# Transposes of the recurrent state on TensorE issued as float32r through aliased SBUF tensors

A Trainium2 kernel in raw Bass, reviewed for correctness before it was run.

## The reference

~~~python
import numpy as np
import jax
import jax.numpy as jnp
def _softmax(x, axis=-1):
    return jax.nn.softmax(x, axis=axis)
def _gelu(x):
    return jax.nn.gelu(x, approximate=True)
def _silu(x):
    return jax.nn.silu(x)
def _sigmoid(x):
    return jax.nn.sigmoid(x)
def _layernorm(x, axis=-1, eps=1e-05):
    m = jnp.mean(x, axis=axis, keepdims=True)
    v = jnp.var(x, axis=axis, keepdims=True)
    return (x - m) / jnp.sqrt(v + eps)
def _scatter_add(tgt, idx, src, axis=0):
    return tgt.at[idx].add(src)
def _segment_sum(src, seg, n):
    return jax.ops.segment_sum(src, seg, n)
kernel_name = 'mk_adj_resnorm_d4_adj_r2_2fde83'
def setup_inputs(seed: int=0):
    np.random.seed(seed)
    _w = jnp.asarray
    def _rec_inputs():
        import jax
        import jax.numpy as jnp
        _gk = jax.random.key(seed)
        x = 7.22e-05 + 1 * jax.random.normal(jax.random.fold_in(_gk, 1), (16, 512, 128), jnp.float32)
        _a = jax.random.bernoulli(jax.random.fold_in(_gk, 2), 0.00390625, (512, 512))
        _a = jnp.logical_or(_a, jnp.eye(512, dtype=bool))
        _af = _a.astype(jnp.float32)
        _af = _af * jax.random.uniform(jax.random.fold_in(_gk, 3), (512, 512), jnp.float32, 0.05, 1)
        adj = _af
        return (x, adj)
    x, adj = _rec_inputs()
    def _L0_gnn_setup():
        import jax, jax.numpy as jnp
        import numpy as np
        B, N, F_IN, F_OUT = (8, 4096, 128, 128)
        EPS = 1e-12
        key = jax.random.key(seed)
        k1, k2, k3, k4 = jax.random.split(key, 4)
        x = jax.random.normal(k1, (B, N, F_IN), dtype=jnp.float32)
        adj = jax.random.uniform(k2, (N, N), dtype=jnp.float32)
        weight = jax.random.normal(k3, (F_IN, F_OUT), dtype=jnp.float32) * 0.05
        bias = jax.random.normal(k4, (F_OUT,), dtype=jnp.float32) * 0.05
        return {'x': x, 'adj': adj, 'weight': weight, 'bias': bias}
    _L0_gnn_all = _L0_gnn_setup()
    _L0_gnn_in = {k: v for k, v in _L0_gnn_all.items() if k in ('weight', 'bias')}
    del _L0_gnn_all
    def _L1_gnn_setup():
        import jax, jax.numpy as jnp
        import numpy as np
        B, N, D = (32, 512, 128)
        TIME_STEP = 5
        key = jax.random.key(seed)
        ks = jax.random.split(key, 12)
        s2 = 1.0 / np.sqrt(2 * D)
        s1 = 1.0 / np.sqrt(D)
        return {'input': jax.random.normal(ks[0], (B, N, D), jnp.float32), 'in_matrix': jax.random.uniform(ks[1], (N, N), jnp.float32), 'out_matrix': jax.random.uniform(ks[2], (N, N), jnp.float32), 'w3_w': jax.random.normal(ks[3], (D, 2 * D), jnp.float32) * s2, 'w3_b': jnp.zeros((D,), jnp.float32), 'u3_w': jax.random.normal(ks[4], (D, D), jnp.float32) * s1, 'u3_b': jnp.zeros((D,), jnp.float32), 'w4_w': jax.random.normal(ks[5], (D, 2 * D), jnp.float32) * s2, 'w4_b': jnp.zeros((D,), jnp.float32), 'w5_w': jax.random.normal(ks[6], (D, 2 * D), jnp.float32) * s2, 'w5_b': jnp.zeros((D,), jnp.float32), 'u5_w': jax.random.normal(ks[7], (D, D), jnp.float32) * s1, 'u5_b': jnp.zeros((D,), jnp.float32), 'time_step': TIME_STEP}
    _L1_gnn_all = _L1_gnn_setup()
    _L1_gnn_in = {k: v for k, v in _L1_gnn_all.items() if k in ('w3_w', 'w3_b', 'u3_w', 'u3_b', 'w4_w', 'w4_b', 'w5_w', 'w5_b', 'u5_w', 'u5_b')}
    del _L1_gnn_all
    def _L2_gnn_setup():
        import jax, jax.numpy as jnp
        import numpy as np
        B, N, C_IN, C_OUT = (8, 1024, 128, 128)
        key = jax.random.key(seed)
        k1, k2, k3 = jax.random.split(key, 3)
        x = jax.random.normal(k1, (B, N, C_IN), dtype=jnp.float32)
        adj = jax.random.uniform(k2, (N, N), dtype=jnp.float32)
        W = jax.random.normal(k3, (C_OUT, C_IN), dtype=jnp.float32) * (1.0 / np.sqrt(C_IN))
        b = jnp.zeros((C_OUT,), dtype=jnp.float32)
        return {'x': x, 'adj': adj, 'W': W, 'b': b}
    _L2_gnn_all = _L2_gnn_setup()
    _L2_gnn_in = {k: v for k, v in _L2_gnn_all.items() if k in ('W', 'b')}
    del _L2_gnn_all
    def _L3_gnn_setup():
        import jax, jax.numpy as jnp
        import numpy as np
        NEG = -9000000000000000.0
        key = jax.random.key(seed)
        k1, k2, k3, k4 = jax.random.split(key, 4)
        B, N, F_in, F_out, MAX_E = (8192, 16, 128, 128, 128)
        inp = jax.random.normal(k1, (B, N, F_in), dtype=jnp.float32)
        adj = jax.random.uniform(k2, (N, N), dtype=jnp.float32)
        limit = 1.414 * np.sqrt(6.0 / (F_in + F_out))
        W = jax.random.uniform(k3, (2, F_in, F_out), dtype=jnp.float32, minval=-limit, maxval=limit)
        e = jnp.ones((1, MAX_E), dtype=jnp.float32)
        stdv = 1.0 / np.sqrt(F_out)
        bias = jax.random.uniform(k4, (F_out,), dtype=jnp.float32, minval=-stdv, maxval=stdv)
        return {'input': inp, 'adj': adj, 'W': W, 'e': e, 'bias': bias}
    _L3_gnn_all = _L3_gnn_setup()
    _L3_gnn_in = {k: v for k, v in _L3_gnn_all.items() if k in ('W', 'e', 'bias')}
    del _L3_gnn_all
    return {'x': x, 'adj': adj, 'L0_gnn_weight': _L0_gnn_in['weight'], 'L0_gnn_bias': _L0_gnn_in['bias'], 'L1_gnn_w3_w': _L1_gnn_in['w3_w'], 'L1_gnn_w3_b': _L1_gnn_in['w3_b'], 'L1_gnn_u3_w': _L1_gnn_in['u3_w'], 'L1_gnn_u3_b': _L1_gnn_in['u3_b'], 'L1_gnn_w4_w': _L1_gnn_in['w4_w'], 'L1_gnn_w4_b': _L1_gnn_in['w4_b'], 'L1_gnn_w5_w': _L1_gnn_in['w5_w'], 'L1_gnn_w5_b': _L1_gnn_in['w5_b'], 'L1_gnn_u5_w': _L1_gnn_in['u5_w'], 'L1_gnn_u5_b': _L1_gnn_in['u5_b'], 'L2_gnn_W': _L2_gnn_in['W'], 'L2_gnn_b': _L2_gnn_in['b'], 'L3_gnn_W': _L3_gnn_in['W'], 'L3_gnn_e': _L3_gnn_in['e'], 'L3_gnn_bias': _L3_gnn_in['bias']}
def reference(x, adj, L0_gnn_weight, L0_gnn_bias, L1_gnn_w3_w, L1_gnn_w3_b, L1_gnn_u3_w, L1_gnn_u3_b, L1_gnn_w4_w, L1_gnn_w4_b, L1_gnn_w5_w, L1_gnn_w5_b, L1_gnn_u5_w, L1_gnn_u5_b, L2_gnn_W, L2_gnn_b, L3_gnn_W, L3_gnn_e, L3_gnn_bias):
    import jax
    import jax.numpy as jnp
    def _L0_gnn_ref(x, adj, weight, bias):
        import jax, jax.numpy as jnp
        import numpy as np
        B, N, F_IN, F_OUT = (8, 4096, 128, 128)
        EPS = 1e-12
        y = jnp.einsum('nm,bmf->bnf', adj, x)
        y = y + x
        y = jnp.einsum('bnf,fo->bno', y, weight) + bias
        norm = jnp.sqrt(jnp.sum(y * y, axis=2, keepdims=True))
        y = y / jnp.maximum(norm, EPS)
        return y
    def _L1_gnn_ref(input, in_matrix, out_matrix, w3_w, w3_b, u3_w, u3_b, w4_w, w4_b, w5_w, w5_b, u5_w, u5_b, time_step):
        import jax, jax.numpy as jnp
        import numpy as np
        B, N, D = (32, 512, 128)
        TIME_STEP = 5
        def step(h, _):
            m_in = jnp.einsum('nm,bmd->bnd', in_matrix, h)
            m_out = jnp.einsum('nm,bmd->bnd', out_matrix, h)
            av = jnp.concatenate([m_in, m_out], axis=-1)
            u3 = h @ u3_w.T + u3_b
            z = jax.nn.sigmoid(av @ w3_w.T + w3_b + u3)
            r = jax.nn.sigmoid(av @ w4_w.T + w4_b + u3)
            hv = jnp.tanh(av @ w5_w.T + w5_b + (r * h @ u5_w.T + u5_b))
            h = (1.0 - z) * h + z * hv
            return (h, None)
        h, _ = jax.lax.scan(step, input, None, length=time_step)
        return h
    def _L2_gnn_ref(x, adj, W, b):
        import jax, jax.numpy as jnp
        import numpy as np
        B, N, C_IN, C_OUT = (8, 1024, 128, 128)
        n = x.shape[1]
        A_hat = adj + jnp.eye(n, dtype=adj.dtype)
        d = jnp.sum(A_hat, axis=-1) ** (-0.5)
        A_norm = d[:, None] * A_hat * d[None, :]
        out = jnp.einsum('nm,bmc->bnc', A_norm, x)
        out = jnp.einsum('bnc,oc->bno', out, W) + b
        return out
    def _L3_gnn_ref(input, adj, W, e, bias):
        import jax, jax.numpy as jnp
        import numpy as np
        NEG = -9000000000000000.0
        h0 = jnp.einsum('bnf,fg->bng', input, W[0])
        h1 = jnp.einsum('bnf,fg->bng', input, W[1])
        m = adj > 0
        idx = jnp.cumsum(m.reshape(-1).astype(jnp.int32)) - 1
        vals = e[0][idx].reshape(adj.shape)
        A = jnp.where(m, vals, jnp.float32(NEG))
        A = jax.nn.softmax(A, axis=1)
        M = jnp.eye(adj.shape[0], dtype=A.dtype)
        out = jnp.einsum('ij,bjg->big', A * M, h0) + jnp.einsum('ij,bjg->big', A * (1.0 - M), h1)
        return out + bias[None, None, :]
    x = _layernorm(x + _L0_gnn_ref(x, adj, L0_gnn_weight, L0_gnn_bias), axis=-1)
    x = _layernorm(x + _L1_gnn_ref(x, adj, adj, L1_gnn_w3_w, L1_gnn_w3_b, L1_gnn_u3_w, L1_gnn_u3_b, L1_gnn_w4_w, L1_gnn_w4_b, L1_gnn_w5_w, L1_gnn_w5_b, L1_gnn_u5_w, L1_gnn_u5_b, 5), axis=-1)
    x = _layernorm(x + _L2_gnn_ref(x, adj, L2_gnn_W, L2_gnn_b), axis=-1)
    x = _layernorm(x + _L3_gnn_ref(x, adj, L3_gnn_W, L3_gnn_e, L3_gnn_bias), axis=-1)
    return x
_drawn_inputs = setup_inputs
def setup_inputs(seed=0):
    import zlib
    import numpy as np
    out = dict(_drawn_inputs(seed))
    spreads = {'L1_gnn_w3_b': (0.0, 0.33),
     'L1_gnn_u3_b': (0.0, 0.295),
     'L1_gnn_w4_b': (0.0, 0.8),
     'L1_gnn_w5_b': (0.0, 0.1),
     'L1_gnn_u5_b': (0.0, 0.1),
     'L2_gnn_b': (0.0, 0.1),
     'L3_gnn_e': (1.0, 0.6)}
    factors = {'L0_gnn_bias': 7.12}
    for name, (base, spread) in spreads.items():
        noise = np.random.default_rng([zlib.crc32(name.encode()), seed]).standard_normal(out[name].shape)
        drawn = base * np.exp(spread * noise) if base else spread * noise
        out[name] = jnp.asarray(drawn.astype(out[name].dtype))
    for name, factor in factors.items():
        out[name] = (out[name] * factor).astype(out[name].dtype)
    return out
~~~

## The kernel before

This version passed the check below.

Parts that the change does not touch are left out, as marked.

~~~python
from contextlib import ExitStack
import concourse.bass as bass
from concourse import mybir
P = 128
B, N, D = 16, 512, 128
T = N // P
STEPS = 5
EPS_NORM, EPS_LN = 1e-12, 1e-5
NEG = -9000000000000000.0
LOWEST = -3.0e38
COUNT_CAP = 200.0
F32 = mybir.dt.float32
F32R = mybir.dt.float32r
BF16 = mybir.dt.bfloat16
I32 = mybir.dt.int32
ALU = mybir.AluOpType
ACT = mybir.ActivationFunctionType
L0, L2, L3 = 0, STEPS + 1, STEPS + 2
UNITS = B * (STEPS + 3)
LAST = B * STEPS
AFTER = B * (STEPS + 1)
LOOP_FROM = 3 * B
LOOPS = STEPS - 3
STATE_LAG = 4
LAGS = {"turn": (0, 0, 0, 0), "add": (2, 1, None, None), "stats": (2, 1, 1, 1), "norm": (4, 3, 2, 2), "split": (5, 4, 3, None),
        "cross": (5, None, 10, None), "back": (6, None, 11, None)}
RING = 8
SLOTS = UNITS + 1 + LAGS["norm"][3] + 1
def stage(u):
    return u // B
def is_step(u):
    return B <= u < AFTER
def is_inner(u):
    return B <= u < LAST
def turn_lag(u):
    if is_inner(u):
        return STATE_LAG
    return 2 if stage(u) == L0 else STATE_LAG + (u - LAST) * 2 // 5 if is_step(u) else 1
def lag(what, u):
    if what == "add" and B - 2 <= u < B:
        return 1
    return LAGS[what][0 if stage(u) == L0 else 1 if is_step(u) else stage(u) - L2 + 2]
NORMED = sorted((u for u in range(UNITS) if not is_inner(u)), key=lambda u: (u + turn_lag(u), -u))
SPLIT = [u for u in NORMED if stage(u) != L3]
def norms_at(s, what):
    return [u for u in NORMED if lag(what, u) is not None and u + turn_lag(u) + lag(what, u) == s]
def by_dve(n):
    return T // 2 if stage(n) == L0 else T if n == UNITS - 1 else 0
SHARED = [u for u in NORMED if by_dve(u)]
ADJ_AT = 9
BEFORE_AT = 2
OWNER_AT = 3
SUM_AT = 3
WEIGHTS_AT = 13
CHOSEN_AT = [B + 8 + 3 * k for k in range(T)]
LATE_AT = [at + 2 for at in CHOSEN_AT]
VALUE_AT = [at + 2 for at in CHOSEN_AT]
SCALE_AT = VALUE_AT[-1] + 3
L2_AT = SCALE_AT + 3
assert L2_AT + T < LOOP_FROM
EXP_AT = AFTER + 3
INV_AT = EXP_AT + T
WEIGH_AT = INV_AT + 1
DIAGONAL_AT = INV_AT + 2
MIX_AT = WEIGH_AT + 2
def turns_at(s):
    found = []
    if is_inner(s - STATE_LAG):
        found.append(("state", s - STATE_LAG))
    if s == ADJ_AT:
        found.append(("adj", 0))
    if MIX_AT <= s < MIX_AT + T:
        found.append(("mix", s - MIX_AT))
    found += [("back", u) for u in norms_at(s, "cross")]
    if s == BEFORE_AT:
        found.append(("before", 0))
    if s == OWNER_AT:
        found.append(("owner", 0))
    if WEIGHTS_AT <= s < WEIGHTS_AT + 2:
        found.append(("weights", s - WEIGHTS_AT))
    if s in CHOSEN_AT:
        found.append(("chosen", CHOSEN_AT.index(s)))
    if s in VALUE_AT:
        found.append(("value", VALUE_AT.index(s)))
    if L2_AT <= s < L2_AT + T:
        found.append(("l2", s - L2_AT))
    if s == DIAGONAL_AT:
        found.append(("diagonal", 0))
    found += [("result", u) for u in norms_at(s, "turn") if is_step(u)]
    return found
TURNS = [x for s in range(SLOTS) for x in turns_at(s)]
TURN_NO = {x: i for i, x in enumerate(TURNS)}
def read_by_act(turn):
    return turn[0] == "back" and stage(turn[1]) == L0
def reads(k):
    return sum(read_by_act(x) == read_by_act(TURNS[k]) for x in TURNS[:k + 1])
def nth(order, u):
    return order.index(u) + 1
def flat(v):
    return v.rearrange("p a n -> p (a n)")
def graph_layers(nc, x, adj, w0, b0, w3, b3, u3, ub3, w4, b4, w5, b5, u5, ub5, w2, b2, wl3, e, bl3, mix_dram, out):
    with ExitStack() as ctx:
        def sb(name, shape, dt=F32):
            return ctx.enter_context(nc.sbuf_tensor(name, shape, dt))
        def sem(name):
            return ctx.enter_context(nc.semaphore(name))
        def bank(name):
            return ctx.enter_context(nc.psum_tensor(name, [P, N], F32))
        res = sb("res", [P, B, T, D])
        nat_hi = sb("nat_hi", [P, B, T, D], F32R)
        nat_lo = sb("nat_lo", [P, B, T, D], F32R)
        feat = sb("feat", [P, B, N])
        adj_hi = sb("adj_hi", [P, T, N], F32R)
        adj_lo = sb("adj_lo", [P, T, N], F32R)
        with nc.sbuf_tensor("mix", [P, T, N], F32) as mix:
            pass
        eye_hi = sb("eye_hi", [P, T, N], F32R)
        with nc.sbuf_tensor("chosen", [P, T, N], F32R) as chosen:
            pass
        with ExitStack() as again:
            _, diag_d = (again.enter_context(nc.sbuf_tensor(n, [P, w], F32)) for n, w in (("above_diag_d", (T - 1) * N), ("diag_d", N)))
        eye_lo = sb("eye_lo", [P, T, N], F32R)
        later = sb("later", [P, T, N])
        with nc.sbuf_tensor("rows", [P, T, N], F32) as rows:
            pass
        with ExitStack() as again:
            diag_m, diag_row = (again.enter_context(nc.sbuf_tensor(n, [P, N], F32)) for n in ("diag_m", "diag_row"))
        feat_hi, feat_lo, reset_hi, reset_lo = (sb(n, [P, N], F32R) for n in ("feat_hi", "feat_lo", "reset_hi", "reset_lo"))
        agg_hi = sb("agg_hi", [P, 2, N], F32R)
        with nc.sbuf_tensor("agg_all", [P, 2, N], F32) as agg_all:
            pass
        agg_lo = sb("agg_lo", [P, 2, N], F32R)
        gate_r = sb("gate_r", [P, 2, N])
        gate_z = sb("gate_z", [P, 2, N])
        cand = sb("cand", [P, 2, N])
        W_R, W_ZR, W_H, U_GATE, U_CAND = range(5)
        w_hi = sb("w_hi", [P, 5, D], F32R)
        w_lo = sb("w_lo", [P, 5, D], F32R)
        W_L0, W_L2, W_L3, W_SELF = range(4)
        with ExitStack() as again:
            _, owner_hi, owner_lo = (again.enter_context(nc.sbuf_tensor(n, [P, w * P], t))
                                     for n, w, t in (("above_owner", 2, F32), ("owner_hi", 1, F32R), ("owner_lo", 1, F32R)))
        w_all = sb("w_all", [P, 4, D])
        owner_b = sb("owner_b", [P, P], BF16)
        C_L2, C_L3 = range(2)
        bias_parts = sb("bias_parts", [P, D], F32R)
        bias_rows = sb("bias_rows", [P, 2, D])
        pick = sb("pick", [P, P], F32R)
        ident = sb("ident", [P, P])
        ones = sb("ones", [P, P])
        B_R, B_Z, B_H = range(3)
        bias = sb("bias", [P, 3])
        neg = sb("neg", [P, 1])
        cap = sb("cap", [P, 1])
        half = sb("half", [P, T])
        length = sb("length", [P, 4, T])
        stats = sb("stats", [P, 4, T, 6])
        mean_var = sb("mean_var", [P, RING, T, 2])
        rstd = sb("rstd", [P, RING, T])
        shift = sb("shift", [P, RING, T])
        e_last = sb("e_last", [P, 1])
        row_sum, row_d, row_max, exp_sum, exp_inv, diag = (sb(n, [P, T]) for n in
                                                          ("row_sum", "row_d", "row_max", "exp_sum", "exp_inv", "diag"))
        before, upto = (gate_r[:, 1, i:i + 1] for i in range(2))
        kcol_int = gate_r[:, 1, 4:5].bitcast(I32)
        kcol, e_col = sb("kcol", [P, 1]), sb("e_col", [P, 1])
        ranks = flat(later[:, :, :]).bitcast(BF16)
        count, mask = ranks[:, 0:T * N], ranks[:, T * N:2 * T * N]
        late = mask
        kk_int = feat[:, 12, 0:P].bitcast(I32)
        kk = feat[:, 12, P:2 * P]
        owner = feat[:, 13, 0:P]
        tri = feat[:, 14, 0:P // 2].bitcast(BF16)
        raw = flat(gate_z[:, :, :])
        RAW_W3, RAW_W4, RAW_W5, RAW_U3, RAW_U5 = 0, 2 * D, 4 * D, 6 * D, 7 * D
        bias_in = gate_r[:, 0, 0:D]
        raw2 = cand[:, 0, 2 * D:3 * D]
        bias_raw = cand[:, 0, 3 * D:3 * D + 5]
        folded = cand[:, 1, 0:3 * D].rearrange("p (a d) -> p a d", a=3)
        agg_ps = [bank(f"agg_ps{i}") for i in range(2)]
        gate_ps = [bank(f"gate_ps{i}") for i in range(2)]
        cand_ps = [bank(f"cand_ps{i}") for i in range(2)]
        turn_ps = [bank(f"turn_ps{i}") for i in range(2)]
        prep_ps = agg_ps + gate_ps
        layer_ps = gate_ps + cand_ps
        first_in, param_in, last_in, stored = sem("first_in"), sem("param_in"), sem("last_in"), sem("stored")
        adj_in = [sem(f"adj_in{t}") for t in range(T)]
        x_in = [sem(f"x_in{b}") for b in range(B)]
        const_made, consts = sem("const_made"), 6
        pick_made, bias_hi_made, bias_made = sem("pick_made"), sem("bias_hi_made"), sem("bias_made")
        chain_dve, chain_pool = sem("chain_dve"), sem("chain_pool")
        ident_made, eye_turned = sem("ident_made"), sem("eye_turned")
        eye_hi_made, eye_lo_made = sem("eye_hi_made"), sem("eye_lo_made")
        folded_made, w_hi_made = sem("folded_made"), sem("w_hi_made")
        adj_copied, adj_hi_made = sem("adj_copied"), sem("adj_hi_made")
        row_sum_made, row_d_made, diag_d_made = sem("row_sum_made"), sem("row_d_made"), sem("diag_d_made")
        rows_again, rows_scaled = sem("rows_again"), sem("rows_scaled")
        mask_made, neg_made, counted, owner_made = sem("mask_made"), sem("neg_made"), sem("counted"), sem("owner_made")
        owner_t_made, late_made, late_added = sem("owner_t_made"), sem("late_made"), sem("late_added")
        max_made, exp_made, mix_made = sem("max_made"), sem("exp_made"), sem("mix_made")
        diag_exp_made, exp_inv_made = sem("diag_exp_made"), sem("exp_inv_made")
        count_made, diag_apart, diag_in, diag_m_made = sem("count_made"), sem("diag_apart"), sem("diag_in"), sem("diag_m_made")
        mix_stored, mix_loaded = sem("mix_stored"), sem("mix_loaded")
        x_hi_made, x_lo_made = sem("x_hi_made"), sem("x_lo_made")
        agg_done, agg_hi_made, agg_lo_made = sem("agg_done"), sem("agg_hi_made"), sem("agg_lo_made")
        gate_done = sem("gate_done")
        z_done, cand_done = sem("z_done"), sem("cand_done")
        feat_hi_made, feat_lo_made = sem("feat_hi_made"), sem("feat_lo_made")
        r_made = sem("r_made")
        reset_made, reset_hi_made, reset_lo_made = sem("reset_made"), sem("reset_hi_made"), sem("reset_lo_made")
        z_made, cand_made = sem("z_made"), sem("cand_made")
        diff_made, move_made, state_made = sem("diff_made"), sem("move_made"), sem("state_made")
        turned = sem("turned")
        turn_read, turn_read_act, rows_read = sem("turn_read"), sem("turn_read_act"), sem("rows_read")
        state_hi_made = sem("state_hi_made")
        squared, length_made, shift_made = sem("squared"), sem("length_made"), sem("shift_made")
        seeded = sem("seeded")
        statted, aggregated = sem("statted"), sem("aggregated")
        rstd_made = sem("rstd_made")
        normed, normed_act = sem("normed"), sem("normed_act")
        split_hi_made, split_lo_made = sem("split_hi_made"), sem("split_lo_made")
        l2_hi_made, mix_hi_made = sem("l2_hi_made"), sem("mix_hi_made")
        def sums(n):
            return res[:, n % B, :, :] if n < AFTER else layer_ps[n % 4][:, :].rearrange("p (t d) -> p t d", t=T)
        def wait_normed(eng, u):
            if by_dve(u):
                eng.wait_ge(normed, nth(SHARED, u))
            if by_dve(u) < T:
                eng.wait_ge(normed_act, nth(NORMED, u))
        def run(eng, slot):
            for s in range(LOOP_FROM):
                slot(s, lambda v: v)
            with eng.Fori(0, LOOPS * B, B) as done:
                for s in range(LOOP_FROM, LOOP_FROM + B):
                    slot(s, lambda v: v + done)
            for s in range(LOOP_FROM + LOOPS * B, SLOTS):
                slot(s, lambda v: v)
        block = ctx.enter_context(nc.Block())
        @block.sync
        def _(sp):
            def col(v):
                return v.rearrange("(d o) -> d o", o=1)
            def row(v):
                return v.rearrange("(o d) -> o d", o=1)
            def load_x(b):
                sp.dma_start(res[:, b, :, :], x[b].rearrange("(p t) d -> p t d", t=T)).then_inc(x_in[b], 16)
            for t in range(T):
                sp.dma_start(rows[:, t, :], adj.rearrange("(p t) m -> t p m", t=T)[t]).then_inc(adj_in[t], 16)
            load_x(0)
            sp.dma_start(w_all[:, W_L0, :], w0).then_inc(first_in, 16)
            sp.dma_start(bias_in, row(b0).to_broadcast([P, D])).then_inc(first_in, 16)
            for b in range(1, 4):
                load_x(b)
            for src, at in ((w3, RAW_W3), (w4, RAW_W4), (w5, RAW_W5)):
                sp.dma_start(raw[:, at:at + 2 * D], src).then_inc(param_in, 16)
            sp.dma_start(raw[:, RAW_U3:RAW_U3 + D], u3).then_inc(param_in, 16)
            sp.dma_start(raw[:, RAW_U5:RAW_U5 + D], u5).then_inc(param_in, 16)
            load_x(4)
            sp.dma_start(raw2, w2).then_inc(param_in, 16)
            for b, at in ((b2, C_L2), (bl3, C_L3)):
                sp.dma_start(bias_rows[:, at, :], row(b).to_broadcast([P, D])).then_inc(param_in, 16)
            for i, v in enumerate((b3, b4, b5, ub3, ub5)):
                sp.dma_start(bias_raw[:, i:i + 1], col(v)).then_inc(param_in, 16)
            sp.dma_start(e_col[:, :], e.rearrange("o k -> k o")).then_inc(param_in, 16)
            sp.dma_start(e_last[:, :], e[0:1, P - 1:P].to_broadcast([P, 1])).then_inc(param_in, 16)
            for b in range(5, B):
                load_x(b)
            sp.wait_ge(eye_lo_made, T)
            sp.dma_start(adj_hi[:, :, :].bitcast(F32), eye_hi[:, :, :].bitcast(F32)).then_inc(adj_copied, 16)
            sp.dma_start(adj_lo[:, :, :].bitcast(F32), eye_lo[:, :, :].bitcast(F32)).then_inc(adj_copied, 16)
            sp.wait_ge(late_added, T)
            sp.dma_start(later[:, :, :], adj.rearrange("(p t) m -> p t m", t=T)).then_inc(rows_again, 16)
            sp.wait_ge(max_made, T)
            sp.dma_start(mix_dram.rearrange("(p t) m -> p t m", t=T), mix[:, :, :]).then_inc(mix_stored, 16)
            sp.dma_start(w_all[:, W_SELF, :], wl3[0]).then_inc(last_in, 16)
            sp.dma_start(w_all[:, W_L3, :], wl3[1]).then_inc(last_in, 16)
            sp.wait_ge(mix_stored, 16)
            sp.wait_ge(turn_read, reads(TURN_NO["l2", T - 1]))
            sp.dma_start(later[:, :, :], mix_dram.rearrange("(p t) m -> p t m", t=T)).then_inc(mix_loaded, 16)
            sp.dma_start(diag[:, :], mix_dram.rearrange("n m -> (n m)")[0:N * N:N + 1]
                         .rearrange("(p t) -> p t", t=T), allow_slow_non_contiguous=True).then_inc(diag_in, 16)
            for u in range(UNITS - B, UNITS):
                wait_normed(sp, u)
                sp.dma_start(out[u % B].rearrange("(p t) d -> p t d", t=T), res[:, u % B, :, :]).then_inc(stored, 16)
            sp.wait_ge(stored, 16 * B)
        PARAMS = 15 * 16
        @block.scalar
        def _(act):
# ... lines 289 to 310 left out
            def slot(s, ahead):
# ... lines 312 to 322 left out
                for n in norms_at(s, "back"):
                    if stage(n) == L0:
                        k = TURN_NO["back", n]
                        act.wait_ge(turned, k + 1)
                        act.activation(feat[:, n, :], turn_ps[k % 2][:, :], ACT.Copy).then_inc(turn_read_act, 1)
                for n in norms_at(s, "norm"):
                    if stage(n) == L0:
# ... lines 330 to 353 left out
                if is_step(s):
# ... lines 355 to 359 left out
                    if s >= 2 * B:
                        act.wait_ge(state_made, ahead(s - 2 * B + 1))
                    act.activation(feat_hi[:, :], feat[:, s % B, :], ACT.Copy).then_inc(feat_hi_made, 1)
                u = s - 1
                if is_step(u):
# ... lines 365 to 378 left out
                for n in norms_at(s, "turn"):
                    if stage(n) == L0:
                        act.wait_ge(gate_done, n + 1)
                        for t in range(T):
                            act.activation(feat[:, n, t * D:(t + 1) * D], layer_ps[n % 4][:, t * D:(t + 1) * D], ACT.Square,
                                           accum_out=length[:, n % 4, t:t + 1]).then_inc(squared, 1)
                if s + 3 < B:
# ... lines 386 to 396 left out
                if 0 <= k < T:
                    act.wait_ge(adj_in[k], 16)
                    if k:
                        act.wait_ge(row_sum_made, k)
                    act.activation(feat[:, 15, :], rows[:, k, :], ACT.Copy, accum_out=row_sum[:, k:k + 1]).then_inc(row_sum_made, 1)
                if s in CHOSEN_AT:
                    k = CHOSEN_AT.index(s)
# ... lines 404 to 451 left out
        def _(pool):
            steps = [0]
            def link(ins):
                steps[0] += 1
                ins.then_inc(chain_pool, 1)
                pool.wait_ge(chain_pool, steps[0])
            link(pool.memset(ident[:, :], 1.0))
            pool.affine_select(ident[:, :], ident[:, :], pattern=[[-1, P]], compare_op=ALU.is_equal, fill=0.0,
                               base=0, channel_multiplier=1).then_inc(ident_made, 1)
            link(pool.memset(ones[:, :], 1.0))
# ... lines 462 to 504 left out
        def _(dve):
# ... lines 506 to 531 left out
            def slot(s, ahead):
# ... lines 533 to 535 left out
                for n in norms_at(s, "back"):
                    if stage(n) == L2:
                        if n == AFTER:
                            dve.wait_ge(turn_read, reads(TURN_NO["diagonal", 0]))
                        dve.tensor_tensor(feat[:, n % B, :], turn_of("back", n)[:, :], diag_row[:, :],
                                          ALU.mult).then_inc(turn_read, 1)
                if s == BEFORE_AT + 1:
# ... lines 543 to 622 left out
                if is_step(u):
                    dve.wait_ge(cand_made, ahead(u - B + 1))
                    dve.tensor_tensor(cand[:, u % 2, :], cand[:, u % 2, :], feat[:, u % B, :],
                                      ALU.subtract).then_inc(diff_made, 1)
                    dve.wait_ge(diff_made, ahead(u - B + 1))
# ... lines 628 to 630 left out
                    dve.wait_ge(move_made, ahead(u - B + 1))
                    dve.tensor_tensor(feat[:, u % B, :], feat[:, u % B, :], cand[:, u % 2, :],
                                      ALU.add).then_inc(state_made, 1)
                u = s - 1
                if is_step(u):
                    dve.wait_ge(r_made, ahead(u - B + 1))
                    dve.tensor_tensor(gate_r[:, u % 2, :], gate_r[:, u % 2, :], feat[:, u % B, :],
                                      ALU.mult).then_inc(reset_made, 1)
                if is_step(s):
                    dve.wait_ge(feat_hi_made, ahead(s - B + 1))
                    dve.tensor_tensor(feat_lo[:, :], feat[:, s % B, :], feat_hi[:, :].bitcast(F32),
                                      ALU.subtract).then_inc(feat_lo_made, 1)
                u = s - 1
# ... lines 644 to 700 left out
                if s == SCALE_AT:
                    dve.wait_ge(row_d_made, 1)
                    dve.wait_ge(turned, TURN_NO["value", T - 1] + 1)
                    for t in range(T):
                        last = dve.tensor_scalar(diag_d[:, t * P:(t + 1) * P], ident[:, :], row_d[:, t:t + 1], None, ALU.mult)
                    last.then_inc(diag_d_made, 1)
                k = s - L2_AT
                if 0 <= k < T:
                    dve.wait_ge(l2_hi_made, k + 1)
                    dve.scalar_tensor_tensor(out=eye_lo[:, k, :], in0=turn_ps[TURN_NO["l2", k] % 2][:, :],
                                             scalar=row_d[:, k:k + 1], in1=eye_hi[:, k, :].bitcast(F32), op0=ALU.mult,
                                             op1=ALU.subtract).then_inc(turn_read, 1)
                if s == INV_AT:
                    dve.wait_ge(exp_made, T)
                    link(dve.reciprocal(exp_inv[:, :], exp_sum[:, :]))
                    dve.wait_ge(diag_exp_made, T)
                    dve.tensor_tensor(diag[:, :], diag[:, :], exp_inv[:, :], ALU.mult).then_inc(exp_inv_made, 1)
                if s == DIAGONAL_AT - 1:
                    dve.wait_ge(exp_inv_made, 1)
                    dve.wait_ge(gate_done, AFTER)
                    dve.wait_ge(cand_done, AFTER - B)
                    for t in range(T):
                        last = dve.tensor_scalar(diag_m[:, t * P:(t + 1) * P], ident[:, :], diag[:, t:t + 1], None, ALU.mult)
                    last.then_inc(diag_m_made, 1)
            run(dve, slot)
        @block.tensor
        def _(pe):
            pe.wait_ge(ident_made, 1)
            def turn_rows(to, m, k):
                for t in range(T):
                    last = pe.transpose(to[:, t * P:(t + 1) * P], m[:, t, k:k + T * (P - 1) + 1:T], ident[:, :])
                return last
            for t in range(T):
                pe.wait_ge(adj_in[t], 16)
                for k in range(T):
                    block = prep_ps[k][:, t * P:(t + 1) * P]
                    last = pe.transpose(block, rows[:, t, k:k + T * (P - 1) + 1:T], ident[:, :])
                    if k == t:
                        last = pe.matmul(block, ident[:, :], ident[:, :], start=False, stop=True,
                                         skip_group_check=True)
                    if t == T - 1:
                        last.then_inc(eye_turned, 1)
            def product(ps, w, hi, lo, start, stop):
                pe.matmul(ps, w_hi[:, w, :], hi, start=start, stop=False, skip_group_check=True)
                pe.matmul(ps, w_lo[:, w, :], hi, start=False, stop=False, skip_group_check=True)
                return pe.matmul(ps, w_hi[:, w, :], lo, start=False, stop=stop, skip_group_check=True)
            def by_rows(ps, m, w, stop):
                for t in range(T):
                    last = pe.matmul(ps[:, t * P:(t + 1) * P], m[:, t * P:(t + 1) * P], w_all[:, w, :], start=False,
                                     stop=stop, skip_group_check=True)
                return last
            def layer(u):
                ps = layer_ps[u % 4]
                w = {L0: W_L0, L2: W_L2, L3: W_L3}[stage(u)]
                if u == 0:
                    pe.wait_ge(first_in, 32)
                    pe.wait_ge(pick_made, 2)
                    pe.wait_ge(bias_made, 1)
                if u == AFTER:
                    pe.wait_ge(w_hi_made, 1)
                if u == UNITS - B:
                    pe.wait_ge(last_in, 32)
                if u < B:
                    if u >= 4:
                        pe.wait_ge(rows_read, u - 4 + 1)
                    pe.matmul(ps[:, :].rearrange("p (t d) -> p t d", t=T), pick[:, :],
                              bias_parts[:, :].rearrange("p (o d) -> p o d", o=1).to_broadcast([P, T, D]), start=True,
                              stop=False, skip_group_check=True)
                else:
                    pe.wait_ge(seeded, u - AFTER + 1)
                if stage(u) == L3:
                    pe.wait_ge(turn_read, reads(TURN_NO["back", u - B]))
                    by_rows(ps, feat[:, u % B, :], W_SELF, False)
                pe.wait_ge(agg_hi_made, u + 1)
                by_rows(ps, agg_all[:, u % 2, :], w, True).then_inc(gate_done, 1)
            def candidate(u, ahead):
                if u >= B + 2:
                    pe.wait_ge(cand_made, ahead(u - 2 - B + 1))
                else:
                    pe.wait_ge(rows_read, u - 2 + 1)
                product(cand_ps[u % 2][:, :], W_H, agg_hi[:, u % 2, :], agg_lo[:, u % 2, :], True, False)
            def slot(s, ahead):
                if s < UNITS:
                    if s < B:
                        pe.wait_ge(x_lo_made, s + 1)
                    elif 2 * B <= s < AFTER:
                        pe.wait_ge(turn_read, ahead(reads(TURN_NO["state", s - B])))
                    else:
                        pe.wait_ge(split_lo_made, nth(SPLIT, s - B))
                    if is_step(s - 2):
                        pe.wait_ge(agg_lo_made, ahead(s - 2 - B + 1))
                    elif s >= 2:
                        pe.wait_ge(agg_hi_made, s - 1)
                    if s == B:
                        pe.wait_ge(turn_read, reads(TURN_NO["adj", 0]))
                    if s == AFTER:
                        pe.wait_ge(turn_read, reads(TURN_NO["l2", T - 1]))
                    if s == AFTER + B:
                        pe.wait_ge(turn_read, reads(TURN_NO["mix", T - 1]))
                    m_hi, m_lo = (adj_hi, adj_lo) if is_step(s) or stage(s) == L3 else (eye_hi, eye_lo)
                    b, ps = s % B, agg_ps[s % 2][:, :]
                    for k in range(T):
                        if s == 0:
                            pe.wait_ge(eye_lo_made, k + 1)
                        pe.matmul(ps, nat_hi[:, b, k, :], m_hi[:, k, :], start=(k == 0), stop=False)
                        pe.matmul(ps, nat_hi[:, b, k, :], m_lo[:, k, :], start=False, stop=False)
                        last = pe.matmul(ps, nat_lo[:, b, k, :], m_hi[:, k, :], start=False, stop=(k == T - 1))
                    last.then_inc(agg_done, 1)
                u = s - 2
                if is_step(u):
                    pe.wait_ge(reset_lo_made, ahead(u - B + 1))
                    product(cand_ps[u % 2][:, :], U_CAND, reset_hi[:, :], reset_lo[:, :], False, True).then_inc(cand_done, 1)
                u = s - 1
                gate = gate_ps[u % 2][:, :]
                parts = agg_hi[:, u % 2, :], agg_lo[:, u % 2, :]
                if is_step(u):
                    if is_step(u - 2):
                        pe.wait_ge(z_made, ahead(u - 2 - B + 1))
                    else:
                        pe.wait_ge(rows_read, u - 4 + 1)
                    if u == B:
                        pe.wait_ge(turn_read, reads(TURN_NO["weights", 1]))
                    pe.wait_ge(feat_lo_made, ahead(u - B + 1))
                    product(gate, U_GATE, feat_hi[:, :], feat_lo[:, :], True, False)
                    pe.wait_ge(agg_lo_made, ahead(u - B + 1))
                    product(gate, W_R, *parts, False, True).then_inc(gate_done, 1)
                    if u >= B + 2:
                        candidate(u, ahead)
                elif 0 <= u < UNITS:
                    layer(u)
                for kind, i in turns_at(s):
                    k = TURN_NO[kind, i]
                    to = turn_ps[k % 2]
                    if k >= 2:
                        if read_by_act(TURNS[k - 2]):
                            pe.wait_ge(turn_read_act, reads(k - 2))
                        if k - 1 > sum(map(read_by_act, TURNS[:k - 1])):
                            pe.wait_ge(turn_read, ahead(sum(not read_by_act(x) for x in TURNS[:k - 1])))
                    if kind in ("state", "result"):
                        pe.wait_ge(state_made, ahead(i - B + 1))
                        for t in range(T):
                            last = pe.transpose(to[:, t * P:(t + 1) * P], feat[:, i % B, t * P:(t + 1) * P], ident[:, :])
                    elif kind == "back":
                        wait_normed(pe, i)
                        for t in range(T):
                            last = pe.transpose(to[:, t * P:(t + 1) * P], res[:, i % B, t, :], ident[:, :])
                    elif kind == "adj":
                        for k in range(T):
                            last = pe.transpose(to[:, k * P:(k + 1) * P], rows[:, k, k:k + T * (P - 1) + 1:T], ident[:, :])
                    elif kind == "l2":
                        pe.wait_ge(rows_scaled, T)
                        pe.wait_ge(diag_d_made, 1)
                        for t in range(T):
                            cols = slice(t * P, (t + 1) * P)
                            last = pe.transpose(to[:, cols], later[:, t, i:i + T * (P - 1) + 1:T], ident[:, :])
                            if t == i:
                                last = pe.matmul(to[:, cols], ident[:, :], diag_d[:, cols], start=False, stop=True,
                                                 skip_group_check=True)
                    elif kind == "mix":
                        pe.wait_ge(mix_made, T)
                        last = turn_rows(to, later, i)
                    elif kind == "before":
                        pe.wait_ge(counted, 1)
                        last = pe.matmul(to[:, 0:1], tri, count[:, T * N - 1:T * N], start=True, stop=True)
                    elif kind == "owner":
                        pe.wait_ge(owner_made, 1)
                        last = pe.transpose(to[:, 0:P], owner, ident[:, :])
                    elif kind == "weights" and i == 0:
                        pe.wait_ge(folded_made, 1)
                        for j in range(3):
                            pe.transpose(to[:, j * D:(j + 1) * D], folded[:, j, :], ident[:, :])
                        last = pe.transpose(to[:, 3 * D:4 * D], raw2, ident[:, :])
                    elif kind == "weights":
                        pe.transpose(to[:, 0:D], raw[:, RAW_U3:RAW_U3 + D], ident[:, :])
                        last = pe.transpose(to[:, D:2 * D], raw[:, RAW_U5:RAW_U5 + D], ident[:, :])
                    elif kind == "chosen":
                        pe.wait_ge(count_made, 2)
                        last = pe.matmul(to[:, :], owner_b[:, :], count[:, i * N:(i + 1) * N], start=True, stop=True)
                    elif kind == "value":
                        pe.wait_ge(turn_read, reads(TURN_NO["chosen", i]))
                        pe.matmul(to[:, :], owner_hi[:, :], chosen[:, i, :], start=True, stop=False)
                        last = pe.matmul(to[:, :], owner_lo[:, :], chosen[:, i, :], start=False, stop=True)
                    elif kind == "diagonal":
                        pe.wait_ge(diag_m_made, 1)
                        last = pe.matmul(to[:, :], ones[:, :], diag_m[:, :], start=True, stop=True)
                    last.then_inc(turned, 1)
                u = s - 1
                if B <= u < B + 2:
                    candidate(u, ahead)
                if is_step(u):
                    pe.wait_ge(r_made, ahead(u - B + 1))
                    product(gate, W_ZR, *parts, False, True).then_inc(z_done, 1)
            run(pe, slot)
_INS = ['x', 'adj', 'L0_gnn_weight', 'L0_gnn_bias', 'L1_gnn_w3_w', 'L1_gnn_w3_b', 'L1_gnn_u3_w', 'L1_gnn_u3_b',
        'L1_gnn_w4_w', 'L1_gnn_w4_b', 'L1_gnn_w5_w', 'L1_gnn_w5_b', 'L1_gnn_u5_w', 'L1_gnn_u5_b', 'L2_gnn_W',
        'L2_gnn_b', 'L3_gnn_W', 'L3_gnn_e', 'L3_gnn_bias']
def kernel(**inputs):
    import numpy as np
    import concourse.bacc as bacc
    from concourse.bass_utils import run_bass_kernel_spmd
    nc = bacc.Bacc("TRN2", target_bir_lowering=False, num_devices=1)
    arrays, args = {}, []
    for name in _INS:
        a = np.ascontiguousarray(inputs[name])
        arrays[f"in_{name}"] = a
        args.append(nc.dram_tensor(f"in_{name}", a.shape, mybir.dt.from_np(a.dtype), kind="ExternalInput").ap())
    args.append(nc.dram_tensor("mix_rows", (N, N), F32, kind="Internal").ap())
    args.append(nc.dram_tensor("out", (B, N, D), F32, kind="ExternalOutput").ap())
    graph_layers(nc, *args)
    r = run_bass_kernel_spmd(nc, [arrays], core_ids=[0])
    return r.results[0]["out"]
~~~

## The change

The transposes that bring the recurrent state back to row layout, kinds "state" and "result", only move data, so the change issues them as float32r instead of fp32 to lighten TensorE's work in the hot steps. `feat_moved` and `ident_moved` are float32r names for the bytes of `feat` and `ident`. Each is allocated and released just before the real tensor takes the same address. The PSUM destination is viewed as float32r, so input, identity and output share one dtype, and the later readers still see the bank as fp32.

~~~diff
--- before.py
+++ after.py
@@ -108,8 +108,10 @@
             return ctx.enter_context(nc.psum_tensor(name, [P, N], F32))
         res = sb("res", [P, B, T, D])
         nat_hi = sb("nat_hi", [P, B, T, D], F32R)
         nat_lo = sb("nat_lo", [P, B, T, D], F32R)
+        with nc.sbuf_tensor("feat_moved", [P, B, N], F32R) as feat_moved:
+            pass
         feat = sb("feat", [P, B, N])
         adj_hi = sb("adj_hi", [P, T, N], F32R)
         adj_lo = sb("adj_lo", [P, T, N], F32R)
         with nc.sbuf_tensor("mix", [P, T, N], F32) as mix:
@@ -145,8 +147,10 @@
         C_L2, C_L3 = range(2)
         bias_parts = sb("bias_parts", [P, D], F32R)
         bias_rows = sb("bias_rows", [P, 2, D])
         pick = sb("pick", [P, P], F32R)
+        with nc.sbuf_tensor("ident_moved", [P, P], F32R) as ident_moved:
+            pass
         ident = sb("ident", [P, P])
         ones = sb("ones", [P, P])
         B_R, B_Z, B_H = range(3)
         bias = sb("bias", [P, 3])
@@ -838,9 +842,9 @@
                             pe.wait_ge(turn_read, ahead(sum(not read_by_act(x) for x in TURNS[:k - 1])))
                     if kind in ("state", "result"):
                         pe.wait_ge(state_made, ahead(i - B + 1))
                         for t in range(T):
-                            last = pe.transpose(to[:, t * P:(t + 1) * P], feat[:, i % B, t * P:(t + 1) * P], ident[:, :])
+                            last = pe.transpose(to[:, t * P:(t + 1) * P].bitcast(F32R), feat_moved[:, i % B, t * P:(t + 1) * P], ident_moved[:, :])
                     elif kind == "back":
                         wait_normed(pe, i)
                         for t in range(T):
                             last = pe.transpose(to[:, t * P:(t + 1) * P], res[:, i % B, t, :], ident[:, :])
~~~

## The check

The check is the build for the chip, then a run in the instruction-level simulator with its race detector on. The run must end, and the outputs must be finite and agree with the reference within bounds. The ways it can end:

A. it passes
B. a data race: two accesses to the same memory (SBUF, PSUM or DRAM) that nothing orders, a PSUM bank conflict among them
C. a semaphore race: a wait that different increments can meet, or an increment or clear that is not ordered with a wait and can change what the wait sees
D. deadlock or hang: instructions wait on each other for ever, whether the build finds the cycle, the simulator stops, or the run times out
E. NaN or inf turns up in an output or on the way
F. wrong values: finite, but they differ from the reference by more than the check allows
G. a read of memory that was never written or still holds another tile's data, or an access out of bounds
H. the build refuses the kernel: no space, an operand or instruction that the hardware rules do not allow, or a check of the builder such as low-precision accumulation
I. the chip stops the program with an error

## The review, before the run

**Aliases.** `feat_moved` is `[P, B, N]` F32R, 32 KiB per partition. Its context closes before `feat = sb("feat", [P, B, N])`, which has the same size, so both take the same address. `ident_moved` and `ident` are both 512 bytes and are allocated the same way. This is the idiom the passing version uses for `mix`, `chosen`, `rows` and `agg_all`. Neither alias is live beside its twin, so peak SBUF does not grow. That matters because the allocations already sum to roughly 206 KiB.

**Read after write.** DVE writes `feat` with `.then_inc(state_made, 1)`, and PE still runs `pe.wait_ge(state_made, ahead(i - B + 1))` before the transposes. Pool finishes `ident` with `.then_inc(ident_made, 1)`, and PE waits on it first. Both tensors are fully written by then, so an address-based simulator finds no NaN fill. Reading through a name that nothing writes looks new here, since the aliases visible before were written under their own names. A check keyed on names could object.

**Write after read.** `feat[:, u % B, :]` is next overwritten by the state of u+16. For an inner step, that update follows from aggregate u+16, which waits for `turn_read` of `("state", u)`, which follows `turned`. A result slot is overwritten by the L2 "back" evacuation, which depends on the normalised result of that same slot. The order is the same as before.

**PSUM banks.** `to = turn_ps[k % 2]`, and the waits on `turn_read` and `turn_read_act` guard reuse. The shape and number of the writes do not change: four 128-column blocks fill the 512-column bank. The element stays 4 bytes, so the 1- and 2-byte packing hazard does not arise. The "l2" accumulation onto a transpose still uses the fp32 form.

**Semaphores and loop.** One `turned` increment per turn remains, for 64 state and 16 result turns. The loop runs two trips of 16 slots. `i % B` and `k % 2` repeat on every trip, so the static indices hold. No wait or increment moved, so no deadlock or semaphore race is added.

**Operand rules.** All three operands are F32R. The inner counts are 128, and the output starts at partition 0. The open rule is whether the build requires a float32r operand to come from a rounding write. DVE writes `feat` as F32 and Pool writes `ident` as F32.

The passing kernel gives evidence against an address-based form of such a rule. `agg_hi` (F32R) and `agg_all` (F32) share bytes, and PE uses both. `adj_hi` is filled by a DMA that writes `.bitcast(F32)` and is then read as F32R. A name-based rule finds no writer of `feat_moved` at all.

**Numerics.** This is the real stake. ACT's write of `feat_hi` as F32R drops low bits, as `feat_lo = feat - feat_hi.bitcast(F32)` shows. If the transpose rounded on read or on its F32R write, the turned state would lose its low part. The low half of the following split would then be about zero in every step, and the final `h` would be rounded too. A kernel that pays for three products per GEMM probably has bounds that would notice.

The Trainium skill's PSUM page says transposes write the input dtype uncast, and calls out no rounding for them. A transpose as pure movement would therefore keep all 32 bits. Its DMA page also describes a float32r source as read as float32. Neither statement is specifically about a float32r transpose, but the first favours exact movement, and the second an exact read.

**Least trust.** `pe.transpose(to[...].bitcast(F32R), feat_moved[...], ident_moved[:, :])` deserves the least. It carries unrounded bits under a rounded type, so the risk is rounding first and refusal at build second.

Chances: A 53%, B 2%, C 1%, D 1%, E 1%, F 22%, G 4%, H 15%, I 1%.

Forecast: A.

## The result

The version read memory that it had not written, or went out of bounds.

~~~text
RuntimeError: Attempt to read data for sbuf tensor ident_moved (id: 43) accessed memory that's potentially conflicting with
  - ident (line 104, 
~~~

## Why

**The fault.** `ident_moved` is allocated and released in two lines: `with nc.sbuf_tensor("ident_moved", [P, P], F32R) as ident_moved:` and `pass`. The next allocation, `ident = sb("ident", [P, P])`, takes the same 512 bytes per partition. Pool writes those bytes under the name `ident`, with `pool.memset(ident[:, :], 1.0)` and then `affine_select`. No changed or printed line writes `ident_moved`. The new transpose nevertheless names it as its identity operand.

The message follows directly: a read for `ident_moved` met bytes that belong to `ident`. "line 104" fits. The first hunk puts the `psum_tensor` return at line 108. Counting back, line 104 is the return in `sb`, through which `ident` was allocated.

**When.** Only the branch `if kind in ("state", "result"):` reads the name. Its first turn in PE order is `("state", 16)`, in slot 20, because B is 16 and `STATE_LAG` is 4. That slot lies before `LOOP_FROM` = 48, so the dynamic loop is not needed for the failure. The message as printed names no instruction.

**Why the older aliases pass.** Where printed lines show both ends, they are written under the name by which they are read; the writes of `mix`, `chosen` and `agg_all` are among the lines left out. `diag_m` shows it fully in printed code:

- It lies on the first 2 KiB of `rows`, at the address of `feat_hi`.
- SP fills `rows` by DMA, and PE reads `rows`.
- ACT writes `feat_hi` in the steps, and PE reads `feat_hi`.
- DVE writes `diag_m[:, t * P:(t + 1) * P]`, and PE reads `diag_m[:, :]` in the "diagonal" turn.

So sharing bytes is accepted. What is new is reading under one name what was written under the other. That the checker goes by the last writing tensor is inferred from this contrast and from the message.

**`feat_moved`.** It is built the same way over `feat`: 32 KiB, read by the same instruction and written by no changed or printed line. The message as printed is cut off and names only `ident_moved`. Whether `feat_moved` would be refused next is not shown, but repairing the identity alone would leave the same pattern there.

**What is not involved.** The `.bitcast(F32R)` on the PSUM destination keeps the same tensor and is not what the message names. No semaphore line changed. `ident_made` and `state_made` still order the real writes before the reads.

**Repair.** None is shown. The sure one is to restore `feat[:, i % B, t * P:(t + 1) * P], ident[:, :]` with the plain fp32 destination. With the two allocations gone as well, that is the earlier version, which passed. With them left in but unread, not run.

To keep the float32r form, the smallest edit drops both names and reads `feat[:, i % B, t * P:(t + 1) * P].bitcast(F32R)` and `ident[:, :].bitcast(F32R)`. Not run. It would cure the mismatch, since reader and writer then name one tensor. The passing version already reads through a bitcast of the written tensor, as in `feat_hi[:, :].bitcast(F32)`, though in no printed line from F32 to F32R.

**Not settled.** It is unknown whether the build takes an F32 tensor viewed as F32R as a PE operand. It is also unknown whether a float32r transpose keeps all 32 bits of the state. The run stopped before any output was compared.

## On a chip

The naming fault by itself would probably do no harm on a chip: the Trainium skill's SBUF page describes an operand as a start address with steps and counts, so the read would fetch the bytes of `ident`, which `pe.wait_ge(ident_made, 1)` orders after their write. Whether the float32r transpose would then give exact values is not shown by anything above.

## The review in hindsight

The review came within a sentence of the fault. It wrote "Reading through a name that nothing writes looks new here" and "A check keyed on names could object", then gave G 4%. The step that went wrong is resting on "an address-based simulator finds no NaN fill". That the simulator goes by address was assumed, and of case G the review argued the NaN part, leaving the part about another tile's data to that one remark about names.

The comfort came from "This is the idiom the passing version uses for `mix`, `chosen`, `rows` and `agg_all`". What is shown to be the same is the allocation. Following `rows` or `diag_m` from write to read shows one name at both ends. Following `ident_moved` shows a declaration and a read.

One supporting claim was also false. "`agg_hi` (F32R) and `agg_all` (F32) share bytes" misreads the order of allocation: `agg_all` is opened after `agg_hi` and released before `agg_lo`, so it shares bytes with `agg_lo`. The evidence built on that pair holds for `agg_lo` (F32R) and `agg_all` instead, since PE reads both of those. Most of the doubt went to rounding and to a build refusal, neither of which came first.

## What to carry to other kernels

When a change adds a second tensor name over bytes already in use, list every write and every read by name, not only by address. Sharing an address for tensors that take turns, each written under its own name before it is read, passed here; reading one name's bytes through the other was refused. A passing kernel's aliases support a new one only if the order of write and read under each name matches too.
